# A change to a kernel

A Trainium2 kernel in raw Bass. Each change is traced through the code before it is run; then its result is given, and at the end why.

## The inputs

From the reference program:

~~~python
kernel_name = 'mk_decoder_postln_d2_seqx_r8_a44d4e'
~~~

The reference program's inputs, by name, type and shape:

~~~text
x: float32 [32, 128, 128]
ctx_1024: float32 [32, 128, 128]
mask_BxS2_bk0: bool [32, 128]
mask_Bx1xSxS2_ik1: int32 [32, 1, 128, 128]
L0_attn_Wk: float32 [128, 128]
L0_attn_Wv: float32 [128, 128]
L0_attn_Wr: float32 [128, 128]
L0_attn_Wo: float32 [128, 128]
L0_attn_spatial_decay: float32 [128]
L0_attn_spatial_first: float32 [128]
L0_attn_mix_k: float32 [128]
L0_attn_mix_v: float32 [128]
L0_attn_mix_r: float32 [128]
L0_xattn_sa_wq: float32 [128, 1024]
L0_xattn_sa_wk: float32 [128, 1024]
L0_xattn_sa_wv: float32 [128, 1024]
L0_xattn_sa_wo: float32 [1024, 128]
L0_xattn_sa_bo: float32 [128]
L0_xattn_ca_wq: float32 [128, 1024]
L0_xattn_ca_wk: float32 [128, 1024]
L0_xattn_ca_wv: float32 [128, 1024]
L0_xattn_ca_wo: float32 [1024, 128]
L0_xattn_ca_bo: float32 [128]
L0_xattn_ln1_g: float32 [128]
L0_xattn_ln1_b: float32 [128]
L0_xattn_ln2_g: float32 [128]
L0_xattn_ln2_b: float32 [128]
L0_xattn_ln3_g: float32 [128]
L0_xattn_ln3_b: float32 [128]
L0_xattn_fc1_w: float32 [128, 512]
L0_xattn_fc1_b: float32 [512]
L0_xattn_fc2_w: float32 [512, 128]
L0_xattn_fc2_b: float32 [128]
L0_ffn_norm_weight: float32 [128]
L0_ffn_gate_w: float32 [8, 128]
L0_ffn_w1: float32 [8, 256, 128]
L0_ffn_b1: float32 [8, 256]
L0_ffn_w2: float32 [8, 128, 256]
L0_ffn_b2: float32 [8, 128]
L1_attn_Wq: float32 [128, 128]
L1_attn_bq: float32 [128]
L1_attn_Wk: float32 [128, 128]
L1_attn_bk: float32 [128]
L1_attn_Wv: float32 [128, 128]
L1_attn_bv: float32 [128]
L1_attn_Wo: float32 [128, 128]
L1_attn_bo: float32 [128]
L1_xattn_Wq: float32 [128, 128]
L1_xattn_bq: float32 [128]
L1_xattn_Wk: float32 [128, 128]
L1_xattn_bk: float32 [128]
L1_xattn_Wv: float32 [128, 128]
L1_xattn_bv: float32 [128]
L1_xattn_Wo: float32 [128, 128]
L1_ffn_gate_w: float32 [8, 128]
L1_ffn_w1: float32 [8, 128, 448]
L1_ffn_w2: float32 [8, 448, 128]
L1_ffn_w3: float32 [8, 128, 448]
~~~

## The kernel

This version passes the check below. Parts that the changes do not touch are left out, as marked.

~~~python
from contextlib import ExitStack
import concourse.bass as bass
from concourse import mybir
F32 = mybir.dt.float32
BF16 = mybir.dt.bfloat16
ALU = mybir.AluOpType
ACT = mybir.ActivationFunctionType
AX = mybir.AxisListType
B, T, D = 32, 128, 128
NB = 4
NIT = B // NB
W = NB * T
BANK = 512
HEADS = 16
GH = 4
NG = NB * HEADS // GH
GB = HEADS // GH
INNER, DH0 = 1024, 64
DH1 = D // HEADS
# ... lines 20 to 33 left out
def done(n, per, k):
    value = n * per + (PRIME + k)
    return max(value, 1) if type(n) is int else value
def build(nc, ins, out):
    ctx = ExitStack()
    with ctx:
        def sb(name, shape, dt=F32):
            return ctx.enter_context(nc.sbuf_tensor(name, shape, dt))
        def sem(name):
            return ctx.enter_context(nc.semaphore(name))
        bank = [ctx.enter_context(nc.psum_tensor(f"bank{i}", [128, BANK], F32)) for i in range(8)]
        X = sb("X", [128, B, D])
        C = sb("C", [128, B, D])
        H = sb("H", [128, B, D])
        X4 = X[:].rearrange("p (i b) d -> p i (b d)", b=NB)
        C4 = C[:].rearrange("p (i b) d -> p i (b d)", b=NB)
        H4 = H[:].rearrange("p (i b) d -> p i (b d)", b=NB)
        ident = sb("ident", [128, 128])
        upper = sb("upper", [128, 128], BF16)
        headmask = sb("headmask", [128, HEADS])
        cosr = sb("cosr", [128, DH1])
        sinr = sb("sinr", [128, DH1])
        slot = sb("slot", [128, CAP])
        rank = sb("rank", [128, 8])
        half = sb("half", [128, NB])
        lneps = sb("lneps", [128, NB])
# ... lines 60 to 63 left out
        rows = {}
# ... lines 65 to 74 left out
        w_l1 = wsmall[:, 4 * D:8 * D]
# ... lines 76 to 89 left out
        res = sb("res", [128, NB, D])
        nrm = sb("nrm", [128, NB, D])
        xb = sb("xb", [128, W])
        xs = sb("xs", [128, W])
        cs = sb("cs", [128, W])
        stats = sb("stats", [128, NB1, 6])
        mv = sb("mv", [128, NB1, 2])
        var = sb("var", [128, NB1])
        rstd = sb("rstd", [128, NB1])
# ... lines 99 to 102 left out
        class Room:
            def __init__(self):
                self.at = 0
# ... lines 106 to 116 left out
        loaded = {k: sem("loaded_" + k) for k in ("consts", "x", "rwkv", "mix", "ctx", "small", "attention", "ff", "mask", "rows",
                                                  "moe1_w13", "moe1_w2")}
        setup_done = sem("setup_done")
        stage_end = sem("stage_end")
        stored = sem("stored")
        primed = {"pe": [], "act": [], "dve": [], "pool": [], "sp": []}
        def signal(name, producer):
            primed[producer].append(sem(name))
            return primed[producer][-1]
        class rk:
            fetched = signal("rk_fetched", "pool")
            xT_ready = signal("rk_xT_ready", "pe")
            xT_sb = signal("rk_xT_sb", "act")
            shift_sb = signal("rk_shift_sb", "act")
            kvr_ready = signal("rk_kvr_ready", "pe")
            exps = signal("rk_exps", "act")
# ... lines 133 to 135 left out
            res_sum = signal("rk_res_sum", "dve")
            stats = signal("rk_stats", "dve")
            rstd = signal("rk_rstd", "pool")
            normed = signal("rk_normed", "dve")
        class at:
            xT_ready = sem("at_xT_ready")
            xT_sb = sem("at_xT_sb")
            qk_ready = sem("at_qk_ready")
            qk_sb = sem("at_qk_sb")
            v_ready = sem("at_v_ready")
            v_sb = sem("at_v_sb")
            scores = sem("at_scores")
            maxes = sem("at_maxes")
            probs = sem("at_probs")
            scaled = sem("at_scaled")
            probsT = sem("at_probsT")
            probsT_sb = sem("at_probsT_sb")
            pv = sem("at_pv")
            heads_sb = sem("at_heads_sb")
            out_ready = sem("at_out_ready")
            xb_sb = sem("at_xb_sb")
            res_sum = sem("at_res_sum")
            stats = sem("at_stats")
            rstd = sem("at_rstd")
            normed = sem("at_normed")
            gained = sem("at_gained")
            affine = sem("at_affine")
        class ff:
            fetched = signal("ff_fetched", "pool")
            xT_ready = signal("ff_xT_ready", "pe")
            xT_sb = signal("ff_xT_sb", "act")
# ... lines 167 to 169 left out
            res_sum = signal("ff_res_sum", "dve")
            xb_sb = signal("ff_xb_sb", "pool")
            stats = signal("ff_stats", "dve")
            rstd = signal("ff_rstd", "pool")
            normed = signal("ff_normed", "dve")
            affine = signal("ff_affine", "pool")
        class g0:
            stats = signal("g0_stats", "dve")
            rstd = signal("g0_rstd", "pool")
            tokens = signal("g0_tokens", "dve")
# ... lines 180 to 183 left out
            gap = signal("g0_gap", "dve")
            gap_exp = signal("g0_gap_exp", "act")
            combine = signal("g0_combine", "dve")
        class m0:
            xT_ready = signal("m0_xT_ready", "pe")
            xT_sb = signal("m0_xT_sb", "act")
            bias = signal("m0_bias", "pe")
            up = signal("m0_up", "pe")
            gelu = signal("m0_gelu", "act")
            down = signal("m0_down", "pe")
            acc = signal("m0_acc", "dve")
            stats = signal("m0_stats", "dve")
# ... lines 196 to 219 stand in the diff
            mask_in_odd = signal("lx_mask_in_odd", "sp")
            mask_f = signal("lx_mask_f", "dve")
            proj_ready = signal("lx_proj_ready", "pe")
            proj_used = signal("lx_proj_used", "act")
            qblk = signal("lx_qblk", "pool")
            scores = signal("lx_scores", "pe")
            silu = signal("lx_silu", "act")
            masked = signal("lx_masked", "dve")
            pv = signal("lx_pv", "pe")
            heads_sb = signal("lx_heads_sb", "act")
            out_ready = signal("lx_out_ready", "pe")
            out_used = signal("lx_out_used", "dve")
            stats = signal("lx_stats", "dve")
            rstd = signal("lx_rstd", "pool")
            normed = signal("lx_normed", "dve")
        class g1:
            fetched = signal("g1_fetched", "pool")
            xT_ready = signal("g1_xT_ready", "pe")
            xT_sb = signal("g1_xT_sb", "act")
# ... lines 239 to 241 left out
            exps = signal("g1_exps", "act")
# ... lines 243 to 245 left out
        class m1:
# ... lines 247 to 260 left out
            res_sum = signal("m1_res_sum", "dve")
            stats = signal("m1_stats", "dve")
            rstd = signal("m1_rstd", "pool")
            normed = signal("m1_normed", "dve")
        def prime(eng, who):
            for s in primed[who]:
                eng.sem_inc(s, PRIME)
        def carry_wait(eng):
            if eng.engine == nc.gpsimd.engine:
                nc.gpsimd.tensor_tensor(carry[:, 0:1], carry[:, 1:2], carry[:, 1:2], ALU.add)
            else:
                nc.scalar.activation(carry[:, 2:3], carry[:, 1:2], ACT.Copy)
        def end_stage(eng, n):
            eng.drain().then_inc(stage_end, 1)
            eng.wait_ge(stage_end, 4 * (n + 1))
        def norm_stats(dve, stage, src, n):
            for b in range(n):
                nc.vector.bn_stats(stats[:, b, :], src[:, b, :])
            dve.drain()
            for b in range(n):
                last = nc.vector.bn_aggr(mv[:, b, :], stats[:, b, :])
            last.then_inc(stage.stats, 1)
        def fetch(pool, stage, pairs_, read, count):
            pool.drain()
            pool.wait_ge(read, count)
            carry_wait(pool)
            for dst, src in pairs_:
                last = nc.gpsimd.tensor_copy(dst[:, :], src)
            last.then_inc(stage.fetched, 1)
        def fetching(pool, fetch_, body, base=0):
# ... lines 291 to 295 left out
        def inv_std(pool, stage, n, eps, source):
            nc.gpsimd.tensor_tensor(var[:, 0:n], source, eps, ALU.add)
            pool.drain()
            nc.gpsimd.tensor_tensor(rstd[:, 0:n], var[:, 0:n], half[:, 0:1].to_broadcast([128, n]), ALU.pow)\
                .then_inc(stage.rstd, 1)
        def normalize(dve, stage, dst, src, n):
            for b in range(n):
                last = nc.vector.tensor_scalar(dst[:, b, :], src[:, b, :], mv[:, b, 0:1], rstd[:, b:b + 1],
                                               ALU.subtract, ALU.mult)
            last.then_inc(stage.normed, 1)
        def row4(name):
            return rows[name][:, :].unsqueeze(1).to_broadcast([128, NB, D])
        def by4(ap):
            return ap.rearrange("p (b d) -> p b d", b=NB)
# ... lines 310 to 410 left out
            def body(n):
                pool.wait_ge(rk.stats, done(n, 1, 1))
                inv_std(pool, rk, NB, lneps[:, 0:NB], mv[:, 0:NB, 1])
            fetching(pool, lambda n: fetch(pool, rk, [(xs, X4[:, n, :])], rk.xT_ready, done(n, 1, 0)), body)
        def steps():
            for n in range(-1, NG + 3):
                ot = (n - GB - 1) // GB if (n - GB - 1) % GB == 0 and n > GB else None
                wo = (n - GB - 2) // GB if (n - GB - 2) % GB == 0 and n > GB + 1 else None
                yield (n, n + 1 if n + 1 < NG else None, n if 0 <= n < NG else None,
                       n - 1 if 1 <= n <= NG else None, ot, wo)
# ... lines 421 to 426 left out
        S_BANK, PT_BANK, O_BANK, W_BANK = 0, 2, 4, 6
        def softmax_pe(pe, stage, n, scores, vaug, probs, probsT_sb, heads, headsT, wo, dh, wring, hook=None):
# ... lines 429 to 466 left out
            def __init__(self, pe, stage, per, first):
                self.pe, self.stage, self.per, self.first, self.count = pe, stage, per, first, 0
            def __call__(self, n):
                if self.count < 2:
                    self.first(n, self.count)
                else:
                    self.pe.wait_ge(self.stage.out_used, done(n, self.per, self.count - 1))
                self.count += 1
                return bank[W_BANK + (self.count - 1) % 2]
        def softmax_act(act, stage, n, nmax, probs, probsT_sb, hook=None):
            def exps(g):
                act.wait_ge(stage.maxes, done(n, NG, g + 1))
                act.wait_ge(stage.probsT, done(n, NG, g - 1))
                for h in range(GH):
                    last = nc.scalar.activation(probs[g % 2][:, h, :], bank[S_BANK + g % 2][:, h * T:(h + 1) * T],
                                                ACT.Exp, bias=nmax[:, g % 4, h:h + 1])
                last.then_inc(stage.probs, 1)
# ... lines 484 to 493 left out
        def softmax_dve(dve, stage, n, nmax, recip, heads, headsT, dh, out_per, xb_, hook=None):
# ... lines 495 to 551 left out
        UNITS = 2 * B
        def need(eng, s, count):
            if count > 0:
                eng.wait_ge(s, count)
# ... lines 556 to 562 left out
            def values(u):
                need(pe, at.xT_sb, u + 1)
                return w_att[unit(u)[0]], at_xT[u % 2][:, 0, :], at_xT[u % 2][:, unit(u)[0], :]
# ... lines 566 to 578 left out
            def turn(step, place, u, g):
                need(pe, at.scaled, 4 * u + g + 1)
                o = ring(step, place)
                for h in range(GH):
                    last = nc.tensor.transpose(o[:, h * T:(h + 1) * T], at_probs[:, g, h, :], ident[:])
                last.then_inc(at.probsT, 1)
# ... lines 585 to 619 left out
            def output(step, place, u):
                wo = w_att[unit(u)[0]][3]
                need(pe, at.heads_sb, 2 * u + 2)
                for t in range(NT0):
                    last = nc.tensor.matmul(ring(step, place)[:, 0:D], at_headsT[:, t, :], wo[:, t * D:(t + 1) * D],
                                            start=(t == 0), stop=(t == NT0 - 1))
                last.then_inc(at.out_ready, 1)
# ... lines 627 to 678 left out
            def exps(u, g):
                act.wait_ge(at.maxes, 4 * u + g + 1)
                need(act, at.probsT, 4 * u - 4 + g + 1)
                for h in range(GH):
                    last = nc.scalar.activation(at_probs[:, g, h, :], bank[g][:, h * T:(h + 1) * T], ACT.Exp,
                                                bias=at_nmax[:, g, h:h + 1], accum_out=at_den[:, g, h:h + 1])
                last.then_inc(at.probs, 1)
            def project(step, place, u, piece):
                act.wait_ge(at.qk_ready, 4 * u + piece + 1)
                dst = (at_q, at_k)[piece // 2][u % 2][:, 4 * (piece % 2):4 * (piece % 2) + 4, :]
                nc.scalar.activation(dst.rearrange("p t n -> p (t n)"), ring(step, place)[:, :], ACT.Copy,
                                     scale=DH0 ** -0.5 if piece < 2 else 1.0).then_inc(at.qk_sb, 1)
            def turned(step, place, u, g):
                act.wait_ge(at.probsT, 4 * u + g + 1)
                need(act, at.pv, 2 * u)
                nc.scalar.activation(at_probsT[:, g, :, :].rearrange("p h t -> p (h t)"), ring(step, place)[:, :],
                                     ACT.Copy).then_inc(at.probsT_sb, 1)
# ... lines 696 to 724 left out
            def heads(step, place, u, half):
                dve.wait_ge(at.pv, 2 * u + half + 1)
                need(dve, at.out_ready, u)
                nc.vector.tensor_copy(at_headsT[:, 4 * half:4 * half + 4, :].rearrange("p t n -> p (t n)"),
                                      ring(step, place)[:, :]).then_inc(at.heads_sb, 1)
            def greatest(u, g):
                dve.wait_ge(at.scores, 2 * u + g // 2 + 1)
                nc.vector.tensor_reduce(at_nmax[:, g, :], bank[g][:, :].rearrange("p (h t) -> p h t", h=GH),
                                        AX.X, ALU.max, negate=True).then_inc(at.maxes, 1)
# ... lines 734 to 777 left out
            def biased(u):
                a, b = unit(u)
                need(pool, at.res_sum, u - 1)
                if a == 1:
                    pool.wait_ge(at.affine, b + 1)
                nc.gpsimd.tensor_tensor(at_xb[u % 2], (X, H)[a][:, b, :], rows[("sa_bo", "ca_bo")[a]][:, :], ALU.add)\
                    .then_inc(at.xb_sb, 1)
# ... lines 785 to 958 left out
        def router0_act(act):
            L4 = g0_logits.rearrange("p (i b) e -> p i (b e)", b=NB)
            with act.Fori(0, NIT) as n:
# ... lines 962 to 968 left out
                nc.scalar.activation(L4[:, n, :], bank[1][:, 0:NB * E0], ACT.Copy).then_inc(g0.logits_sb, 1)
            act.wait_ge(g0.gap, PRIME + 1)
            nc.scalar.activation(g0_gap, g0_gap, ACT.Exp).then_inc(g0.gap_exp, 1)
# ... lines 972 to 978 left out
        def moe0_pe(pe):
            with pe.Fori(0, NIT) as n:
                pe.wait_ge(m0.xT_sb, done(n, 2, 1))
# ... lines 982 to 985 left out
                pe.wait_ge(m0.xT_sb, done(n, 2, 2))
# ... lines 987 to 989 left out
                last.then_inc(m0.bias, 1)
# ... lines 991 to 1009 left out
        def moe0_act(act):
            c4 = combine0.rearrange("p (i b) e -> p i (b e)", b=NB)
            with act.Fori(0, NIT) as n:
                act.drain()
                act.wait_ge(m0.down, done(n, E0, 0))
                carry_wait(act)
                act.drain()
                act.wait_ge(m0.acc, done(n, E0 + 1, 0))
                carry_wait(act)
                nc.scalar.activation(m0_tT[:, :], H4[:, n, :], ACT.Copy)
                nc.scalar.activation(m0_c.rearrange("p b e -> p (b e)"), c4[:, n, :], ACT.Copy)\
                    .then_inc(m0.xT_sb, 1)
                act.wait_ge(m0.xT_ready, done(n, 1, 1))
                nc.scalar.activation(m0_cT[:, :], bank[6][0:E0, :], ACT.Copy).then_inc(m0.xT_sb, 1)
                for k in range(E0 * NH0):
# ... lines 1025 to 1028 left out
                    nc.scalar.activation(m0_h[e % 2][:, t, :], bank[k % 4][:, :], ACT.Gelu,
                                         bias=cols["b1"][:, k:k + 1]).then_inc(m0.gelu, 1)
        def moe0_dve(dve):
            with dve.Fori(0, NIT) as n:
                dve.wait_ge(m0.bias, done(n, 1, 1))
                nc.vector.scalar_tensor_tensor(res[:].rearrange("p b d -> p (b d)"), X4[:, n, :], 2.0,
                                               bank[7][:, :], ALU.mult, ALU.add).then_inc(m0.acc, 1)
                dve.drain()
                for e in range(E0):
                    dve.wait_ge(m0.down, done(n, E0, e + 1))
                    for b in range(NB):
                        last = nc.vector.scalar_tensor_tensor(res[:, b, :], bank[4 + e % 2][:, b * D:(b + 1) * D],
                                                              m0_c[:, b, e:e + 1], res[:, b, :], ALU.mult, ALU.add)
                    last.then_inc(m0.acc, 1)
                    dve.drain()
                norm_stats(dve, m0, res, NB)
                dve.wait_ge(m0.rstd, done(n, 1, 1))
                normalize(dve, m0, by4(X4[:, n, :]), res, NB)
                dve.drain()
        def moe0_pool(pool):
            with pool.Fori(0, NIT) as n:
# ... lines 1050 to 1073 stand in the diff
            with eng.Fori(0, (NIT - 2) // 2) as i:
                body(i * 2 + 1, 1, True, True)
# ... lines 1076 to 1252 stand in the diff
        lx_mi = [r.take(NB, T).bitcast(mybir.dt.int32) for _ in range(2)]
        lx_mf = r.take(NB, T)
        lx_mT = [r.take(NB, T) for _ in range(2)]
        lx_q = [r.take(W) for _ in range(2)]
        lx_k = [r.take(W) for _ in range(2)]
        lx_v = [r.take(NB, D) for _ in range(2)]
        lx_qblk = [r.take(HEADS, T) for _ in range(2)]
        lx_w = [r.take(GH, T) for _ in range(3)]
        lx_heads = r.take(D)
        lx_headsT = r.take(D)
        NPROJX = 6
        def projx_pe(pe, n, k):
            if k == 2:
                pe.wait_ge(lx.mask_f, done(n, 1, 1))
            pe.wait_ge(lx.proj_used, done(n, NPROJX, k))
            o = bank[6]
            if k == 0:
                pe.wait_ge(lx.fetched, done(n, 1, 1))
            if k < 2:
                for b in range(NB):
                    last = nc.tensor.transpose(o[:, b * T:(b + 1) * T], (xs, cs)[k][:, b * D:(b + 1) * D], ident[:])
            elif k == 2:
                for b in range(NB):
                    last = nc.tensor.transpose(o[:, b * T:(b + 1) * T], lx_mf[:, b, :], ident[:])
            elif k < 5:
# ... lines 1278 to 1282 left out
            last.then_inc(lx.proj_ready, 1)
        def projx_act(act, n, s, k):
            dst = (lx_xT[:, :], lx_cT[:, :], lx_mT[s].rearrange("p b t -> p (b t)"), lx_q[s][:, :], lx_k[s][:, :],
                   lx_v[s].rearrange("p b d -> p (b d)"))[k]
            act.wait_ge(lx.proj_ready, done(n, NPROJX, k + 1))
            if k in (3, 4):
                bias = cols[("l1x_bq", "l1x_bk")[k - 3]]
                last = nc.scalar.activation(dst, bank[6][:, :], ACT.Identity, bias=bias[:, 0:1])
            else:
                last = nc.scalar.activation(dst, bank[6][:, :], ACT.Copy)
            last.then_inc(lx.proj_used, 1)
# ... lines 1294 to 1296 left out
        def stepsx():
            for n in range(-1, NG + 4):
                ot = (n - GB - 1) // GB if (n - GB - 1) % GB == 0 and n > GB else None
                wo = (n - GB - 2) // GB if (n - GB - 2) % GB == 0 and n > GB + 1 else None
                yield n, (n + 1 if n + 1 < NG else None), (n - 1 if 1 <= n <= NG else None), ot, wo
        PROJ_X = list(range(3, 3 + NPROJX))
        def attnx_pe(pe):
            def body(n, s, behind, ahead):
                used = 0
                for step, g_s, g_v, b_ot, b_wo in stepsx():
                    if g_s is not None:
# ... lines 1308 to 1310 left out
                        pe.wait_ge(lx.silu, done(n, NG, g_s - 1))
                        nc.tensor.matmul(bank[S_BANK + g_s % 2][:], lx_k[s][:, b * T:(b + 1) * T],
                                         lx_qblk[b % 2][:, (g_s % GB) * GH:(g_s % GB + 1) * GH, :]
                                         .rearrange("p h t -> p (h t)"), start=True, stop=True)\
                            .then_inc(lx.scores, 1)
                    if g_v is not None:
                        b = g_v // GB
                        pe.wait_ge(lx.masked, done(n, NG, g_v + 1))
                        if g_v % GB == 0:
                            pe.wait_ge(lx.heads_sb, done(n, 2 * NB, 2 * b - 2))
# ... lines 1321 to 1325 left out
                        last.then_inc(lx.pv, 1)
                    if b_ot is not None:
                        pe.wait_ge(lx.heads_sb, done(n, 2 * NB, 2 * b_ot + 1))
                        pe.wait_ge(lx.out_used, done(n, NB, b_ot))
                        nc.tensor.transpose(bank[7][:, 0:128], lx_heads[:, :], ident[:])\
                            .then_inc(lx.out_ready, 1)
# ... lines 1332 to 1338 left out
        def attnx_act(act):
            def body(n, s, behind, ahead):
# ... lines 1341 to 1360 left out
        def attnx_dve(dve):
# ... lines 1362 to 1369 left out
            def body(n, s, behind, ahead):
# ... lines 1371 to 1394 left out
            def first():
                mask(0, 0)
                v_bias(0, 0)
# ... lines 1398 to 1411 left out
            def first():
                fetchx(0)
                qblk(0, 0, 0, done(0, NG, 0))
# ... lines 1415 to 1648 left out
        def moe1_pool(pool):
            def inv(n):
                pool.wait_ge(m1.stats, done(n, 1, 1))
                inv_std(pool, m1, NB1, lneps[:, 0:1].to_broadcast([128, NB1]), mv[:, 0:NB1, 1])
            def body(n):
# ... lines 1654 to 1672 left out
        N_CONST, N_MIX, N_SMALL, N_FF, N_ROWS = 6, 5, 4, 6, len(rows) + len(cols) - 5
        @blk.sync
        def _(sp):
# ... lines 1676 to 1712 left out
            load(w_l1[:, 0:QKV], ins["l1_wqkv"], "small")
            load(w_l1[:, QKV:QKV + D], ins["l1_wo"], "small")
            load(w_l1x, ins["l1x_w"].rearrange("n c o -> c n o"), "small")
            load(gate1[:, :], ins["gate1"], "small")
# ... lines 1717 to 1724 left out
            for k, t in loaded.items():
# ... lines 1726 to 1729 left out
        def _(pool):
            prime(pool, "pool")
            nc.gpsimd.memset(half[:, :], -0.5)
            nc.gpsimd.memset(lneps[:, :], LN_EPS)
# ... lines 1734 to 1748 left out
            pool.wait_ge(loaded["x"], 16)
            rwkv_pool(pool)
            end_stage(pool, 0)
            end_stage(pool, 1)
            pool.wait_ge(loaded["rows"], 16 * N_ROWS)
            pool.wait_ge(loaded["consts"], 16 * N_CONST)
            pool.wait_ge(loaded["ctx"], 16)
            attention_pool(pool)
            end_stage(pool, 2)
            ffn_pool(pool)
            end_stage(pool, 3)
            router0_pool(pool)
# ... lines 1761 to 1769 stand in the diff
            end_stage(pool, 7)
            router1_pool(pool)
            end_stage(pool, 8)
            moe1_pool(pool)
        @blk.tensor
        def _(pe):
            prime(pe, "pe")
            pe.wait_ge(loaded["consts"], 16 * N_CONST)
            pe.wait_ge(loaded["x"], 16)
            pe.wait_ge(setup_done, 3)
            rwkv_pe(pe)
            end_stage(pe, 0)
            end_stage(pe, 1)
            pe.wait_ge(loaded["attention"], 16 * 8)
            pe.wait_ge(loaded["ctx"], 16)
            attention_pe(pe)
            end_stage(pe, 2)
            pe.wait_ge(loaded["ff"], 16 * N_FF)
# ... lines 1788 to 1793 left out
            pe.wait_ge(loaded["small"], 16 * N_SMALL)
# ... lines 1795 to 1800 left out
            pe.wait_ge(loaded["moe1_w13"], 32)
            pe.wait_ge(loaded["moe1_w2"], 16)
            moe1_pe(pe)
        @blk.scalar
        def _(act):
            prime(act, "act")
            act.wait_ge(loaded["mix"], 16 * N_MIX)
            act.wait_ge(setup_done, 1)
            nc.scalar.activation(rk_ewc, cols["decay"][:, :], ACT.Exp, scale=1.0 / T)
            nc.scalar.activation(rk_u, cols["first"][:, :], ACT.Copy, scale=1.0 / T)
            act.drain()
            nc.scalar.activation(rk_ew[:, :, 1:T], rk_ew[:, :, 1:T], ACT.Identity, bias=rk_ewc[:, 0:1])
# ... lines 1813 to 1816 left out
            act.wait_ge(loaded["rows"], 16 * N_ROWS)
# ... lines 1818 to 1833 left out
        def _(dve):
            prime(dve, "dve")
            dve.wait_ge(loaded["mix"], 16 * N_MIX)
            dve.wait_ge(loaded["rwkv"], 16)
            dve.wait_ge(setup_done, 1)
            dve.wait_ge(loaded["mask"], 64)
# ... lines 1840 to 1924 left out
~~~

## The check

Each version is built for the chip and then run in the instruction-level simulator with its race detector on. The run must end, and the outputs must be finite and agree with the reference within bounds. A version can fail by a data race, a semaphore race, a deadlock, NaN or inf, wrong values, a read of memory that it has not written, or a refusal by the build. The simulator fills memory that was never written with NaN and refuses most reads of bytes that still belong to an earlier tile.

## Change 1, to the kernel above

~~~diff
--- before.py
+++ after.py
@@ -196,24 +196,32 @@
             rstd = signal("m0_rstd", "pool")
             normed = signal("m0_normed", "dve")
         class l1:
-            fetched = signal("l1_fetched", "pool")
-            proj_ready = signal("l1_proj_ready", "pe")
-            proj_used = signal("l1_proj_used", "dve")
-            roped = signal("l1_roped", "pool")
-            kblk = signal("l1_kblk", "pool")
-            scores = signal("l1_scores", "pe")
-            maxes = signal("l1_maxes", "dve")
-            probs = signal("l1_probs", "act")
-            probsT = signal("l1_probsT", "pe")
-            probsT_sb = signal("l1_probsT_sb", "act")
-            pv = signal("l1_pv", "pe")
-            heads_sb = signal("l1_heads_sb", "dve")
-            out_ready = signal("l1_out_ready", "pe")
-            out_used = signal("l1_out_used", "dve")
-            xb_sb = signal("l1_xb_sb", "pool")
-            stats = signal("l1_stats", "dve")
-            rstd = signal("l1_rstd", "pool")
-            normed = signal("l1_normed", "dve")
+            tables = sem("l1_tables")
+            tables_ready = sem("l1_tables_ready")
+            tables_sb = sem("l1_tables_sb")
+            tables_w = sem("l1_tables_w")
+            turned = sem("l1_turned")
+            xT_sb = sem("l1_xT_sb")
+            recipT_sb = sem("l1_recipT_sb")
+            qk = sem("l1_qk")
+            turned_halves = sem("l1_turned_halves")
+            kblk = sem("l1_kblk")
+            scores = sem("l1_scores")
+            maxes = sem("l1_maxes")
+            probs = sem("l1_probs")
+            recips = sem("l1_recips")
+            probsT = sem("l1_probsT")
+            probsT_act = sem("l1_probsT_act")
+            probsT_dve = sem("l1_probsT_dve")
+            pv = sem("l1_pv")
+            heads_sb = sem("l1_heads_sb")
+            v = sem("l1_v")
+            v_sb = sem("l1_v_sb")
+            out_ready = sem("l1_out_ready")
+            xb_sb = sem("l1_xb_sb")
+            res_sum = sem("l1_res_sum")
+            stats = sem("l1_stats")
+            rstd = sem("l1_rstd")
         class lx:
             fetched = signal("lx_fetched", "pool")
             mask_in_even = signal("lx_mask_in_even", "sp")
@@ -1050,24 +1058,35 @@
                 pool.wait_ge(m0.stats, done(n, 1, 1))
                 inv_std(pool, m0, NB, lneps[:, 0:NB], mv[:, 0:NB, 1])
         r = Room()
-        l1_xT = r.take(W)
-        l1_qk = r.take(NB, 2 * D)
-        l1_c = r.take(NB, 2 * D)
-        l1_s = r.take(NB, 2 * D)
-        l1_rot = r.take(NB, 2 * D)
-        l1_q = [r.take(W) for _ in range(2)]
-        l1_k = [r.take(W) for _ in range(2)]
-        l1_v = [r.take(NB, HEADS, DH1 + 1) for _ in range(2)]
-        l1_kblk = [r.take(HEADS, T) for _ in range(2)]
-        l1_probs = [r.take(GH, T) for _ in range(2)]
-        l1_probsT = [r.take(GH, T) for _ in range(2)]
-        l1_heads = [r.take(D)] * 2
-        l1_headsT = r.take(1, 128)
-        l1_nmax = r.take(4, GH)
-        l1_recip = r.take(2, GH)
-        OUT1 = NB * 2
-        NPROJ1 = 1 + NB + 2
+        QUAD = 4
+        HD = DH1 // 2
+        l1_plain = r.take(4, D)
+        l1_turn = r.take(2, D)
+        l1_trig = r.take(4, T)
+        l1_bias = r.take(4)
+        l1_slot = r.take(QUAD)
+        l1_wturned = r.take(2, D)
+        l1_expand = r.take(D, parts=HEADS)
+        l1_xT = [r.take(T) for _ in range(3)]
+        l1_half = [r.take(2, 2, T) for _ in range(2)]
+        l1_qk = [r.take(2, T) for _ in range(2)]
+        l1_kblk = [r.take(QUAD, T) for _ in range(2)]
+        l1_v = [r.take(QUAD, D) for _ in range(3)]
+        l1_probs = [r.take(QUAD, QUAD, T) for _ in range(2)]
+        l1_probsT = [r.take(QUAD, QUAD, T) for _ in range(2)]
+        l1_nmax = [r.take(QUAD, QUAD) for _ in range(2)]
+        l1_den = [r.take(HEADS) for _ in range(2)]
+        l1_recip = [r.take(HEADS) for _ in range(2)]
+        l1_recipT = r.take(T, parts=HEADS)
+        l1_headsT = r.take(D)
+        l1_xb = [r.take(D) for _ in range(2)]
+        l1_res = [r.take(D) for _ in range(2)]
+        l1_stats = r.take(6)
+        l1_mv = [r.take(2) for _ in range(2)]
+        l1_var = r.take(1)
+        l1_rstd = [r.take(1) for _ in range(2)]
         QKV = 3 * D
+        TURNED_ON_DVE = 2
         def pairs(eng, first, body):
             first()
             body(0, 0, False, True)
@@ -1076,177 +1095,246 @@
                 body(i * 2 + 2, 0, True, True)
             body(NIT - 1, 1, True, False)
         STATS_STEP, NORM_STEP = 0, 3
-        PROJ_STEPS = [0, 1, 2, 3, 4, 10, 11]
-        def proj1_pe(pe, n, k):
-            if k > NB:
-                pe.wait_ge(l1.roped, done(n, 1, 1))
-            pe.wait_ge(l1.proj_used, done(n, NPROJ1, k))
-            o = bank[6]
-            if k == 0:
-                pe.wait_ge(l1.fetched, done(n, 1, 1))
-            if k == 0:
-                for b in range(NB):
-                    last = nc.tensor.transpose(o[:, b * T:(b + 1) * T], xs[:, b * D:(b + 1) * D], ident[:])
-            elif k <= NB:
-                b = k - 1
-                last = nc.tensor.matmul(o[:, 0:QKV], l1_xT[:, b * T:(b + 1) * T], w_l1[:, 0:QKV],
-                                        start=True, stop=True)
+        def ring1(b, g):
+            return bank[4 + (4 * b + g) % 2]
+        def turned1(eng, b, g):
+            if b < 0:
+                return
+            if g == TURNED_ON_DVE:
+                eng.wait_ge(l1.probsT_dve, b + 1)
             else:
-                j = k - NB - 1
-                for b in range(NB):
-                    last = nc.tensor.transpose(o[:, b * T:(b + 1) * T], l1_rot[:, b, j * D:(j + 1) * D], ident[:])
-            last.then_inc(l1.proj_ready, 1)
-        def proj1_dve(dve, n, s, k):
-            o = bank[6]
-            if k == 1:
-                dve.wait_ge(l1.roped, done(n, 1, 0))
-            dve.wait_ge(l1.proj_ready, done(n, NPROJ1, k + 1))
-            if k == 0:
-                last = nc.vector.tensor_copy(l1_xT[:, :], o[:, :])
-            elif k <= NB:
-                b = k - 1
-                nc.vector.tensor_tensor(l1_qk[:, b, :], o[:, 0:2 * D], rows["l1_bqkv"][:, 0:2 * D], ALU.add)
-                last = nc.vector.tensor_tensor(l1_v[s][:, b, :, 0:DH1],
-                                               o[:, 2 * D:3 * D].rearrange("p (h d) -> p h d", d=DH1),
-                                               rows["l1_bqkv"][:, 2 * D:3 * D].rearrange("p (h d) -> p h d", d=DH1),
-                                               ALU.add)
-            elif k == NB + 1:
-                last = nc.vector.tensor_scalar(l1_q[s][:, :], o[:, :], DH1 ** -0.5, None, ALU.mult)
-            else:
-                last = nc.vector.tensor_copy(l1_k[s][:, :], o[:, :])
-            last.then_inc(l1.proj_used, 1)
-        class OutRing1:
-            def __init__(self, pe, stage, per):
-                self.pe, self.stage, self.per, self.count = pe, stage, per, 0
-            def __call__(self, n):
-                self.pe.wait_ge(self.stage.out_used, done(n, self.per, self.count))
-                self.count += 1
-                return bank[7]
+                eng.wait_ge(l1.probsT_act, 3 * b + (0, 1, None, 2)[g] + 1)
         def attn1_pe(pe):
-            def body(n, s, behind, ahead):
-                def scores(g):
-                    b = g // GB
-                    if g % GB == 0:
-                        pe.wait_ge(l1.kblk, done(n, NB, b + 1))
-                    nc.tensor.matmul(bank[S_BANK + g % 2][:], l1_q[s][:, b * T:(b + 1) * T],
-                                     l1_kblk[b % 2][:, (g % GB) * GH:(g % GB + 1) * GH, :]
-                                     .rearrange("p h t -> p (h t)"), start=True, stop=True)\
-                        .then_inc(l1.scores, 1)
-                def hook(step):
-                    if ahead and step in PROJ_STEPS:
-                        proj1_pe(pe, n + 1, PROJ_STEPS.index(step))
-                softmax_pe(pe, l1, n, scores, l1_v[s], l1_probs, l1_probsT, l1_heads, l1_headsT,
-                           w_l1[:, QKV:QKV + D], DH1, OutRing1(pe, l1, OUT1), hook)
-            def first():
-                for k in range(NPROJ1):
-                    proj1_pe(pe, 0, k)
-            pairs(pe, first, body)
+            def tables():
+                pe.wait_ge(l1.tables, 1)
+                for k in range(4):
+                    nc.tensor.transpose(bank[4][:, k * T:(k + 1) * T], l1_plain[:, k, :], ident[:])
+                for k in range(2):
+                    nc.tensor.transpose(bank[5][:, k * T:(k + 1) * T], l1_turn[:, k, :], ident[:])
+                nc.tensor.transpose(bank[5][0:HEADS, 2 * T:3 * T], headmask[:, :], ident[:]).then_inc(l1.tables_ready, 1)
+            def tokens(t):
+                need(pe, l1.v_sb, min(t, B - 1) + 1)
+                need(pe, l1.res_sum, t - 1)
+                need(pe, l1.xT_sb, min(t + 2, B))
+                if t + 2 < B:
+                    last = nc.tensor.transpose(bank[7][:, 0:T], X[:, t + 2, :], ident[:])
+                if 1 <= t <= B:
+                    pe.wait_ge(l1.recips, t)
+                    last = nc.tensor.transpose(bank[7][0:HEADS, T:2 * T], l1_recip[(t - 1) % 2], ident[:])
+                last.then_inc(l1.turned, 1)
+            def project(b):
+                xT = l1_xT[b % 3]
+                pe.wait_ge(l1.xT_sb, b + 1)
+                need(pe, l1.turned_halves, b)
+                for k, w in enumerate((w_l1[:, 0:D], l1_wturned[:, 0, :], w_l1[:, D:2 * D], l1_wturned[:, 1, :])):
+                    last = nc.tensor.matmul(bank[6][:, k * T:(k + 1) * T], w, xT, start=True, stop=True)
+                last.then_inc(l1.qk, 1)
+            def score(b):
+                pe.wait_ge(l1.kblk, b + 1)
+                need(pe, l1.probs, QUAD * b)
+                for i in range(QUAD):
+                    p = 32 * i
+                    last = nc.tensor.matmul(bank[i][:, :], l1_qk[b % 2][p:p + 32, 0, :],
+                                            l1_kblk[b % 2][p:p + 32, :, :].rearrange("p s t -> p (s t)"),
+                                            start=True, stop=True)
+                last.then_inc(l1.scores, 1)
+            def turn(b, g):
+                pe.wait_ge(l1.probs, QUAD * b + g + 1)
+                turned1(pe, b - (g < 2), (g - 2) % 4)
+                for h in range(QUAD):
+                    last = nc.tensor.transpose(ring1(b, g)[:, h * T:(h + 1) * T], l1_probs[b % 2][:, g, h, :], ident[:])
+                last.then_inc(l1.probsT, 1)
+            def weigh(b):
+                turned1(pe, b, TURNED_ON_DVE)
+                turned1(pe, b, 3)
+                pe.wait_ge(l1.xT_sb, min(b + 3, B - 1) + 1)
+                pe.wait_ge(l1.recipT_sb, b + 1)
+                pe.wait_ge(l1.v_sb, b + 1)
+                for s in range(QUAD):
+                    for j in range(QUAD):
+                        nc.tensor.matmul(bank[7][32 * j:32 * j + 32, 0:T], l1_v[b % 3][:, s, 32 * j:32 * j + 32],
+                                         l1_probsT[b % 2][:, j, s, :], start=(s == 0), stop=(s == QUAD - 1),
+                                         skip_group_check=True)
+                nc.tensor.matmul(bank[7][:, T:2 * T], l1_expand, l1_recipT, start=True, stop=True).then_inc(l1.pv, 1)
+            def output(t):
+                if 1 <= t <= B:
+                    pe.wait_ge(l1.heads_sb, t)
+                    nc.tensor.matmul(bank[7][:, 0:D], l1_headsT, w_l1[:, QKV:QKV + D], start=True, stop=True)\
+                        .then_inc(l1.out_ready, 1)
+                if 0 <= t + 1 < B:
+                    if t < 1:
+                        pe.wait_ge(l1.xT_sb, t + 3)
+                    nc.tensor.matmul(bank[7][:, D:2 * D], l1_xT[(t + 1) % 3], w_l1[:, 2 * D:3 * D],
+                                     start=True, stop=True).then_inc(l1.v, 1)
+            tables()
+            pe.wait_ge(l1.tables_sb, 1)
+            pe.wait_ge(l1.tables_w, 1)
+            for t in range(-2, B + 1):
+                now = 0 <= t < B
+                if now:
+                    score(t)
+                if t >= 1:
+                    turn(t - 1, 3)
+                tokens(t)
+                if 0 <= t + 1 < B:
+                    project(t + 1)
+                if now:
+                    turn(t, 0)
+                if t >= 1:
+                    weigh(t - 1)
+                if now:
+                    turn(t, 1)
+                output(t)
+                if now:
+                    turn(t, 2)
         def attn1_act(act):
-            with act.Fori(0, NIT) as n:
-                softmax_act(act, l1, n, l1_nmax, l1_probs, l1_probsT)
+            def exps(b, g):
+                act.wait_ge(l1.maxes, QUAD * b + g + 1)
+                need(act, l1.probsT, QUAD * (b - 2) + g + 1)
+                for h in range(QUAD):
+                    last = nc.scalar.activation(l1_probs[b % 2][:, g, h, :], bank[g][:, h * T:(h + 1) * T], ACT.Exp,
+                                                bias=l1_nmax[b % 2][:, g, h:h + 1],
+                                                accum_out=l1_den[b % 2][:, QUAD * g + h:QUAD * g + h + 1])
+                last.then_inc(l1.probs, 1)
+            def turned(b, g):
+                act.wait_ge(l1.probsT, QUAD * b + g + 1)
+                need(act, l1.pv, b - 1)
+                nc.scalar.activation(l1_probsT[b % 2][:, g, :, :].rearrange("p h t -> p (h t)"), ring1(b, g)[:, :],
+                                     ACT.Copy).then_inc(l1.probsT_act, 1)
+            def tokens(t):
+                act.wait_ge(l1.turned, t + 3)
+                if t + 2 < B:
+                    nc.scalar.activation(l1_xT[(t + 2) % 3], bank[7][:, 0:T], ACT.Copy).then_inc(l1.xT_sb, 1)
+                if 1 <= t <= B:
+                    need(act, l1.pv, t - 1)
+                    nc.scalar.activation(l1_recipT, bank[7][0:HEADS, T:2 * T], ACT.Copy).then_inc(l1.recipT_sb, 1)
+            for t in range(-2, B + 1):
+                now = 0 <= t < B
+                if t >= 1:
+                    turned(t - 1, 3)
+                tokens(t)
+                if now:
+                    exps(t, 0)
+                    exps(t, 1)
+                    turned(t, 0)
+                    exps(t, 2)
+                    turned(t, 1)
+                    exps(t, 3)
         def attn1_dve(dve):
-            def body(n, s, behind, ahead):
-                def hook(step):
-                    if ahead and step - 1 in PROJ_STEPS:
-                        proj1_dve(dve, n + 1, 1 - s, PROJ_STEPS.index(step - 1))
-                    if behind and step == STATS_STEP:
-                        norm_stats(dve, l1, res, NB)
-                    if behind and step == NORM_STEP:
-                        norm1(n - 1)
-                softmax1_dve(dve, l1, n, l1_nmax, l1_recip, l1_heads, l1_headsT, hook)
-            def norm1(n):
-                dve.wait_ge(l1.rstd, done(n, 1, 1))
-                normalize(dve, l1, by4(X4[:, n, :]), res, NB)
-                dve.drain()
-            def first():
-                for k in range(NPROJ1):
-                    proj1_dve(dve, 0, 0, k)
-            pairs(dve, first, body)
-            norm_stats(dve, l1, res, NB)
-            norm1(NIT - 1)
-        def softmax1_dve(dve, stage, n, nmax, recip, heads, headsT, hook):
-            used = 0
-            for step, g_s, g_t, g_v, b_ot, b_wo in steps():
-                if g_s is not None:
-                    dve.wait_ge(stage.scores, done(n, NG, g_s + 1))
-                    nc.vector.tensor_reduce(nmax[:, g_s % 4, :],
-                                            bank[S_BANK + g_s % 2][:, :].rearrange("p (h t) -> p h t", h=GH),
-                                            AX.X, ALU.max, negate=True).then_inc(stage.maxes, 1)
-                hook(step)
-                if g_v is not None:
-                    dve.wait_ge(stage.pv, done(n, NG, g_v + 1))
-                    if g_v % GB == 0:
-                        b = g_v // GB
-                        dve.wait_ge(stage.out_ready, done(n, OUT1, b * 2 - 1 if b else 0))
-                    o = bank[O_BANK + g_v % 2][:, 0:GH * (DH1 + 1)].rearrange("p (h d) -> p h d", h=GH)
-                    nc.vector.reciprocal(recip[:, g_v % 2, :], o[:, :, DH1])
-                    dve.drain()
-                    q = g_v % GB
-                    nc.vector.tensor_tensor(
-                        heads[0][:, q * GH * DH1:(q + 1) * GH * DH1].rearrange("p (h d) -> p h d", h=GH),
-                        o[:, :, 0:DH1], recip[:, g_v % 2, :].unsqueeze(2).to_broadcast([128, GH, DH1]), ALU.mult)\
-                        .then_inc(stage.heads_sb, 1)
-                if b_ot is not None:
-                    dve.wait_ge(stage.out_ready, done(n, OUT1, used + 1))
-                    nc.vector.tensor_copy(headsT[:, 0, :], bank[7][:, 0:128]).then_inc(stage.out_used, 1)
-                    used += 1
-                if b_wo is not None:
-                    dve.wait_ge(stage.out_ready, done(n, OUT1, used + 1))
-                    if b_wo == 0:
-                        dve.wait_ge(stage.xb_sb, done(n, 1, 1))
-                    nc.vector.tensor_tensor(res[:, b_wo, :], bank[7][:, 0:D], xb[:, b_wo * D:(b_wo + 1) * D],
-                                            ALU.add).then_inc(stage.out_used, 1)
-                    used += 1
+            def greatest(b, g):
+                dve.wait_ge(l1.scores, b + 1)
+                nc.vector.tensor_reduce(l1_nmax[b % 2][:, g, :], bank[g][:, :].rearrange("p (h t) -> p h t", h=QUAD),
+                                        AX.X, ALU.max, negate=True).then_inc(l1.maxes, 1)
+            def recip(b):
+                dve.wait_ge(l1.probs, QUAD * (b + 1))
+                need(dve, l1.turned, b + 2)
+                nc.vector.reciprocal(l1_recip[b % 2], l1_den[b % 2]).then_inc(l1.recips, 1)
+            def turned(b):
+                dve.wait_ge(l1.probsT, QUAD * b + TURNED_ON_DVE + 1)
+                need(dve, l1.pv, b - 1)
+                nc.vector.tensor_copy(l1_probsT[b % 2][:, TURNED_ON_DVE, :, :].rearrange("p h t -> p (h t)"),
+                                      ring1(b, TURNED_ON_DVE)[:, :]).then_inc(l1.probsT_dve, 1)
+            def rope(b):
+                dve.wait_ge(l1.qk, b + 1)
+                need(dve, l1.kblk, b - 1)
+                for k in range(4):
+                    last = nc.vector.scalar_tensor_tensor(l1_half[b % 2][:, k // 2, k % 2, :],
+                                                          bank[6][:, k * T:(k + 1) * T], l1_bias[:, k:k + 1],
+                                                          l1_trig[:, k, :], ALU.add, ALU.mult)
+                last.then_inc(l1.turned_halves, 1)
+            def heads(b):
+                dve.wait_ge(l1.pv, b + 1)
+                need(dve, l1.out_ready, b)
+                nc.vector.tensor_copy(l1_headsT, bank[7][:, 0:T])
+                dve.drain()
+                nc.vector.tensor_tensor(l1_headsT, bank[7][:, T:2 * T], l1_headsT, ALU.mult).then_inc(l1.heads_sb, 1)
+            def values(b):
+                dve.wait_ge(l1.v, b + 1)
+                need(dve, l1.pv, b - 2)
+                for s in range(QUAD):
+                    spot = (l1_v[b % 3][:, s, :], bank[7][:, D:2 * D], rows["l1_bqkv"][:, 2 * D:3 * D])
+                    dst, src, bias = (ap.rearrange("p (j c) -> p j c", c=32)[:, :, DH1 * s:DH1 * (s + 1)] for ap in spot)
+                    last = nc.vector.tensor_tensor(dst, src, bias, ALU.add)
+                last.then_inc(l1.v_sb, 1)
+            def residual(b):
+                dve.wait_ge(l1.out_ready, b + 1)
+                dve.wait_ge(l1.xb_sb, b + 1)
+                nc.vector.tensor_tensor(l1_res[b % 2], bank[7][:, 0:D], l1_xb[b % 2], ALU.add).then_inc(l1.res_sum, 1)
+                dve.drain()
+                nc.vector.bn_stats(l1_stats, l1_res[b % 2])
+                dve.drain()
+                nc.vector.bn_aggr(l1_mv[b % 2], l1_stats).then_inc(l1.stats, 1)
+            def normal(b):
+                dve.wait_ge(l1.rstd, b + 1)
+                nc.vector.tensor_scalar(X[:, b, :], l1_res[b % 2], l1_mv[b % 2][:, 0:1], l1_rstd[b % 2][:, 0:1],
+                                        ALU.subtract, ALU.mult)
+            bias = rows["l1_bqkv"]
+            halves = [ap.rearrange("p (h g d) -> p h g d", g=2, d=HD) for ap in
+                      (bias[:, 0:D], bias[:, D:2 * D], l1_plain[:, 1, :], l1_plain[:, 3, :], l1_turn[:, 1, :])]
+            cos_, sin_ = (ap[:, 0:HD].unsqueeze(1).to_broadcast([128, HEADS, HD]) for ap in (cosr, sinr))
+            nc.vector.tensor_copy(l1_plain[:, 0, :], bias[:, 0:D])
+            nc.vector.tensor_copy(l1_plain[:, 2, :], bias[:, D:2 * D])
+            cos2 = l1_turn[:, 0, :].rearrange("p (h g d) -> p h g d", g=2, d=HD)
+            for g in range(2):
+                nc.vector.tensor_copy(halves[2][:, :, g, :], halves[0][:, :, 1 - g, :])
+                nc.vector.tensor_copy(halves[3][:, :, g, :], halves[1][:, :, 1 - g, :])
+                nc.vector.tensor_copy(cos2[:, :, g, :], cos_)
+                last = nc.vector.tensor_scalar(halves[4][:, :, g, :], sin_, 1.0 if g else -1.0, None, ALU.mult)
+            last.then_inc(l1.tables, 1)
+            nc.vector.tensor_reduce(l1_slot, headmask[:, :].rearrange("p (i s) -> p s i", s=QUAD), AX.X, ALU.max)
+            for v in l1_v:
+                nc.vector.memset(v, 0.0)
+            dve.wait_ge(l1.tables_ready, 1)
+            for k in range(4):
+                nc.vector.tensor_copy(l1_bias[:, k:k + 1], bank[4][:, k * T:k * T + 1])
+                nc.vector.tensor_scalar(l1_trig[:, k, :], bank[5][:, (k % 2) * T:(k % 2 + 1) * T],
+                                        DH1 ** -0.5 if k < 2 else 1.0, None, ALU.mult)
+            nc.vector.tensor_copy(l1_expand, bank[5][0:HEADS, 2 * T:3 * T]).then_inc(l1.tables_sb, 1)
             dve.drain()
+            for t in range(-1, B + 2):
+                now = 0 <= t < B
+                if 1 <= t <= B:
+                    recip(t - 1)
+                    turned(t - 1)
+                if now:
+                    greatest(t, 0)
+                    greatest(t, 1)
+                if 0 <= t + 1 < B:
+                    rope(t + 1)
+                if now:
+                    greatest(t, 2)
+                    greatest(t, 3)
+                if t >= 2:
+                    normal(t - 2)
+                if 1 <= t <= B:
+                    heads(t - 1)
+                    residual(t - 1)
+                if 0 <= t + 1 < B:
+                    values(t + 1)
         def attn1_pool(pool):
-            def rope(n):
-                pool.wait_ge(l1.proj_used, done(n, NPROJ1, 1 + NB))
-                pool.wait_ge(l1.proj_ready, done(n, NPROJ1, 0))
-                qk = l1_qk.rearrange("p b (h d) -> p (b h) d", d=DH1)
-                nh = NB * 2 * HEADS
-                c, s, o = (t.rearrange("p b (h d) -> p (b h) d", d=DH1) for t in (l1_c, l1_s, l1_rot))
-                nc.gpsimd.tensor_tensor(c, qk, cosr[:, :].unsqueeze(1).to_broadcast([128, nh, DH1]), ALU.mult)
-                nc.gpsimd.tensor_tensor(s, qk, sinr[:, :].unsqueeze(1).to_broadcast([128, nh, DH1]), ALU.mult)
+            def biased(b):
+                need(pool, l1.res_sum, b - 1)
+                nc.gpsimd.tensor_tensor(l1_xb[b % 2], X[:, b, :], rows["l1_bo"][:, :], ALU.add).then_inc(l1.xb_sb, 1)
+            def keys(b):
+                pool.wait_ge(l1.turned_halves, b + 1)
+                need(pool, l1.scores, b - 1)
+                nc.gpsimd.tensor_tensor(l1_qk[b % 2], l1_half[b % 2][:, :, 0, :], l1_half[b % 2][:, :, 1, :], ALU.add)
                 pool.drain()
-                m = DH1 // 2
-                nc.gpsimd.tensor_tensor(o[:, :, 0:m], c[:, :, 0:m], s[:, :, m:DH1], ALU.subtract)
-                nc.gpsimd.tensor_tensor(o[:, :, m:DH1], c[:, :, m:DH1], s[:, :, 0:m], ALU.add)\
-                    .then_inc(l1.roped, 1)
+                nc.gpsimd.tensor_tensor(l1_kblk[b % 2], l1_qk[b % 2][:, 1, :].unsqueeze(1).to_broadcast([128, QUAD, T]),
+                                        l1_slot[:, :].unsqueeze(2).to_broadcast([128, QUAD, T]), ALU.mult)\
+                    .then_inc(l1.kblk, 1)
+            def inv(b):
+                pool.wait_ge(l1.stats, b + 1)
+                nc.gpsimd.tensor_tensor(l1_var, l1_mv[b % 2][:, 1:2], lneps[:, 0:1], ALU.add)
                 pool.drain()
-            def kblk(n, s, b, free):
-                if b == 0:
-                    pool.wait_ge(l1.proj_used, done(n, NPROJ1, NPROJ1))
-                pool.wait_ge(l1.scores, free)
-                nc.gpsimd.tensor_tensor(l1_kblk[b % 2],
-                                        l1_k[s][:, b * T:(b + 1) * T].unsqueeze(1).to_broadcast([128, HEADS, T]),
-                                        headmask[:, :].unsqueeze(2).to_broadcast([128, HEADS, T]), ALU.mult)\
-                    .then_inc(l1.kblk, 1)
-            def body(n, s, behind, ahead):
-                if ahead:
-                    fetch1(n + 1)
-                kblk(n, s, 1, done(n, NG, 0))
+                nc.gpsimd.tensor_tensor(l1_rstd[b % 2], l1_var, half[:, 0:1], ALU.pow).then_inc(l1.rstd, 1)
                 pool.drain()
-                pool.wait_ge(l1.stats, done(n, 1, 0))
-                carry_wait(pool)
-                if behind:
-                    inv_std(pool, l1, NB, lneps[:, 0:NB], mv[:, 0:NB, 1])
-                nc.gpsimd.tensor_tensor(by4(xb[:, :]), by4(X4[:, n, :]), row4("l1_bo"), ALU.add)\
-                    .then_inc(l1.xb_sb, 1)
-                kblk(n, s, 2, done(n, NG, GB))
-                if ahead:
-                    rope(n + 1)
-                kblk(n, s, 3, done(n, NG, 2 * GB))
-                if ahead:
-                    kblk(n + 1, 1 - s, 0, done(n, NG, 3 * GB))
-            def fetch1(n):
-                fetch(pool, l1, [(xs, X4[:, n, :])], l1.proj_ready, done(n, NPROJ1, 1 - NPROJ1))
-            def first():
-                fetch1(0)
-                rope(0)
-                kblk(0, 0, 0, done(0, NG, 0))
-            pairs(pool, first, body)
-            pool.wait_ge(l1.stats, done(NIT, 1, 0))
-            inv_std(pool, l1, NB, lneps[:, 0:NB], mv[:, 0:NB, 1])
+            for t in range(-1, B + 1):
+                if 0 <= t + 1 < B:
+                    keys(t + 1)
+                    biased(t + 1)
+                if t >= 1:
+                    inv(t - 1)
         r = Room()
         lx_xT = r.take(W)
         lx_cT = r.take(W)
@@ -1761,9 +1849,13 @@
             end_stage(pool, 4)
             moe0_pool(pool)
             end_stage(pool, 5)
-            for v in l1_v:
-                nc.gpsimd.memset(v[:, :, :, DH1], 1.0)
-            pool.drain()
+            turned_w = [w.rearrange("p (n h g d) -> p n h g d", n=2, g=2, d=HD) for w in
+                        (l1_wturned.rearrange("p n d -> p (n d)"), w_l1[:, 0:2 * D])]
+            pool.wait_ge(loaded["small"], 16 * N_SMALL)
+            for n in range(2):
+                for g in range(2):
+                    last = nc.gpsimd.tensor_copy(turned_w[0][:, n, :, g, :], turned_w[1][:, n, :, 1 - g, :])
+            last.then_inc(l1.tables_w, 1)
             attn1_pool(pool)
             end_stage(pool, 6)
             attnx_pool(pool)
~~~

### Trace

1. Hunks.
- Hunk 1: the `l1` semaphores change from primed `signal` to 26 plain `sem`, starting at 0.
- Hunk 2: new Room layout (`l1_plain`, `l1_trig`, `l1_xT` ×3, `l1_v` ×3, `l1_den` and others), `QUAD = 4`, `HD = 4`.
- Hunk 3: the stage is unrolled per batch on PE, ACT, DVE and Pool. Scores use banks 0-3, `ring1` banks 4/5, the projection bank 6, and everything else bank 7.
- Hunk 4: the Pool memset of `l1_v` is replaced by four copies into `l1_wturned` after `loaded["small"]`.

2. Semaphores and space. Eight semaphores are added. The printed names total under the 256 on the core, of which some are reserved. The Room limit is in lines left out, so no space sum is formed. The largest old buffers (`l1_kblk` 2×2048, four of 1024) are gone.

3. Weights on DVE. `rows["l1_bqkv"]`, `cosr`, `headmask` were waited for in earlier stages, with `end_stage` between. Pool waits for `loaded["small"]` before reading `w_l1`. PE has `pe.wait_ge(loaded["small"], 16 * N_SMALL)`. Both reads are ordered.

4. Tables. DVE writes `l1_plain` and `l1_turn` in disjoint parts and increments `l1.tables` on the last. PE waits for it, then transposes into banks 4 and 5. DVE waits for `tables_ready`, PE for `tables_sb`. `l1_slot` and the `l1_v` memsets come before `dve.drain()`. Pool reads `l1_slot` after `turned_halves`, which follows that drain. PE reads `l1_v` after `v_sb`.

5. Row-tiled scores. Row tile i writes `bank[i]`, so the four tiles use four banks. Can ACT's `exps(b, g)` meet DVE's `greatest(b, g)` in one bank? ACT waits `maxes >= 4b+g+1`. `score(b)` waits `probs >= 4b`, which covers both readers of the previous batch.

6. Bank 7, t = -2. `tokens(-2)`: all three `need` counts are ≤ 0, so it transposes X[0] and `turned` = 1. ACT waits `turned >= 1`, copies, and `xT_sb` = 1. `output(-2)`: t+1 = -1, so nothing is issued.

7. Bank 7, t = -1. `tokens(-1)` needs `xT_sb >= 1`, transposes X[1], `turned` = 2. `output(-1)` waits `xT_sb >= 2` before writing columns D:2D, so ACT is out of the bank. DVE `values(0)` waits `v >= 1`.

8. Bank 7, t = 0. `tokens(0)` needs `v_sb >= 1` and `xT_sb >= 2`. `output(0)` waits `xT_sb >= 3`, which ACT's `tokens(0)` supplies. Closed by that wait.

9. Middle trip, t = 5.
- `tokens(5)` needs `v_sb >= 6` (`values(5)`), `res_sum >= 4` (`residual(3)`, which read the output of `output(4)`), `xT_sb >= 7`, `recips >= 5`. ACT's `recipT` copy from `tokens(4)` was awaited by `weigh(3)` (`recipT_sb >= 4`).
- `weigh(4)` waits `xT_sb >= 8` and `recipT_sb >= 5`, both ACT reads of `tokens(5)`.
- `heads(4)` waits `pv >= 5`. `output(5)` waits `heads_sb >= 5`.

10. Inside `output(t)`, 1 ≤ t ≤ 30, there are two matmuls into bank 7. The first writes 0:D and increments `out_ready`. The second writes D:2D and increments `l1.v`. DVE `residual(t-1)` waits only `out_ready >= t` and `xb_sb >= t`, then reads `bank[7][:, 0:D]`. Does anything hold that read back until the second matmul ends? At t = 1, DVE's earlier waits are `probs`, `turned >= 2`, `probsT`, `scores`, `qk`, `pv >= 1`. All name PE work before `output(1)`. `dve.wait_ge(l1.v, b + 1)` comes in `values(2)`, after `residual(0)`. `xb_sb >= 1` comes from `biased(0)`, issued at Pool's t = -1 and long done. PE does not wait either: `if t < 1` skips the only wait before the second matmul. So the TensorE write of bank 7 D:2D and the VectorE read of bank 7 0:D are unordered, on all 128 partitions. The Trainium skill, "PSUM — Partial Sum Buffer", states that two engines on one bank × quadrant collide even at disjoint columns. This is a bank conflict, on every trip from t = 1 to 30.

11. Is there a deadlock before t = 1?
- PE t = 0: `score(0)` needs `kblk >= 1`, from `keys(0)` ← `rope(0)` ← `project(0)` at t = -1. `project(1)` needs `turned_halves >= 1`. `turn(0,0)` needs `probs >= 1`. ACT first needs `turned >= 3`, given by `tokens(0)` earlier.
- ACT order is `exps 0, 1`, `turned(0,0)`, `exps 2`. DVE `rope(1)` needs `qk >= 2`, issued before the turns. `turn(0,2)` waits `probsT_act >= 1`, which ACT gives.
- t = 1: `score(1)` needs `probs >= 4` and `kblk >= 2`. `keys(1)` needs `rope(1)`. `turn(0,3)` waits `probsT_act >= 2`. `tokens(1)` needs `v_sb >= 2` and `recips >= 1`. `weigh(0)` needs `probsT_dve >= 1`, `probsT_act >= 3`, `xT_sb >= 4`. All are reachable, so `output(1)` is reached.

12. SBUF reuse.
- `l1_den[b%2]` is rewritten by `exps(b+2)`. It follows ACT's `tokens(b+2)`, which waits `turned`, and that followed `recips >= b+2`.
- `l1_nmax`: `greatest(b+2)` waits `scores`, which followed `probs >= 4(b+2)`.
- `l1_xT[(t+2)%3]` was last read by `output(t-2)`'s v matmul, and `tokens(t)` needs a later `v_sb`.
- `l1_res[b%2]`: `normal(b-2)` reads it, then the drain in `heads(b)` precedes `residual(b)`.
- `l1_mv[b%2]`: `inv(b-2)` is covered by `rstd` in `normal(b-2)`.
- `X[:, b]`: `normal(b)` follows `xb_sb >= b+1` and the chain from the transpose.
- `l1_stats` is separated by drains.
Each has an ordering line.

13. Ring banks. `ring1(b,g)` alternates 4/5 with g. `turn(b,g)` waits for the copy of the previous use: g=0 waits DVE's (b-1,2), g=1 waits ACT count 3(b-1)+3. ACT and DVE readers sit in a bank one at a time.

14. Last trips. `tokens(32)` needs `v_sb >= 32`, `xT_sb >= 32`, `recips >= 32`, all reachable totals. `turned` ends at 35, and ACT waits 35. In `output(31)` and `output(32)` only the first matmul is issued.

15. Operands. `heads` and `residual` take one PSUM input each. In `weigh`, the column tiles are in separate quadrants and each starts at s = 0. Output partition 32j+8s+d is head 4j+s, which matches `l1_probsT[:, j, s]`. Pool touches no PSUM.

16. Weighing. No build refusal, hang or unwritten read follows from the printed lines. The one unclosed fault is step 10: nothing orders the v matmul against `residual`'s read of bank 7, on any schedule, first at t = 1. The two touch disjoint bytes, so values could stay right if the detector tracked only addresses. The check counts a PSUM bank conflict as a race, so the forecast is failure by data race.

Verdict before the run: it fails with a data race (chance of passing: 22 in 100).

### Result

The version failed with a data race.

~~~text
PsumBankConflict: PSUM bank conflict (core 0): DVE READ(bank7) and the earlier PE WRITE(bank7) both use PSUM bank 7, partitions 0-31, and nothing orders them: the earlier instruction is PE instruction #6237 and engine DVE is only synchronized with PE instructions through #6236.
Prior Instruction I-9407 :  PE Matmult out=[dt.float32@bank7_set+128:[[512, 128], [1, 128]]] in=[dt.float32@wsmall_set+768:[[1536, 128], [1, 128]], dt.float32@work_set+1928:[[18000, 128], [1, 128]]] start_tensor_calc=True stop_tensor_calc=True tile_size=(128, 128) tile_position=(0, 0)  update:S[l1_v]++1
Current Instruction I-21323 : DVE TensorTensor wait:S[l1_xb_sb]>=1 out=[dt.float32@work_set+14952:[[18000, 128], [1, 128]]] in=[dt.float32@bank7_set:[[512, 128], [1, 128]], dt.float32@work_set+14696:[[18000, 128], [1, 128]]] op=AluOpType.add  update:S[l1_res_sum]++1
~~~

## Trying a fix

Step 10 found it: PE #6237 (I-9407, `l1_v`) writes bank 7 columns 128 to 255, while `residual(0)`, I-21323, is synchronized only through #6236. The read needs `l1.v` at `b + 3`, capped at `B`; waiting in `residual` keeps both PE matmuls together.

~~~diff
--- before.py
+++ after.py
@@ -1259,4 +1259,5 @@
             def residual(b):
                 dve.wait_ge(l1.out_ready, b + 1)
+                dve.wait_ge(l1.v, min(b + 3, B))
                 dve.wait_ge(l1.xb_sb, b + 1)
                 nc.vector.tensor_tensor(l1_res[b % 2], bank[7][:, 0:D], l1_xb[b % 2], ALU.add).then_inc(l1.res_sum, 1)
~~~

`output(b + 1)` issues the v matmul of batch `b + 2`, so `l1.v` then stands at `b + 3`; for b = 30 and 31 it stays at 32, which the cap allows. No PE wait lies between the two matmuls, so no cycle forms. The next write to bank 7, in `tokens(b + 2)`, already needs `res_sum >= b + 1`. The remaining risk is a later fault in values or in a stage that the conflict hid. Chance of passing: 87 in 100.

The patched version passed the check.

The run confirms that the added wait orders `residual` after the v matmul; the patched version was not run on a chip. The patch cures the fault and keeps the change whole. It gives up only the overlap of that read with the matmul, which the bank does not allow. In place of the patch, a PE wait for `l1.res_sum` at `t` before the v matmul in `output(t)` for t ≥ 1 would also separate them; no run tested it. Together with the patch it would deadlock, since `residual(t - 1)` would wait for that matmul.

## Why change 1 failed

The deciding rule is in the message and in the Trainium skill, "PSUM — Partial Sum Buffer": two engines must be ordered per bank × quadrant, even at disjoint columns. Before the change, `OutRing1` waited for `out_used` before each write to bank 7.

By the same page a chip raises `PSUM_COLLISION` (status 1004) when the two overlap, and the colliding read mostly returns wrong data; not run on a chip.

The trace in hindsight. Step 10 decided it, with the pair and the trip that the message reports. One phrase there is false: "All name PE work before `output(1)`". `l1.probs` is incremented by ACT in `exps`; `probs >= 4` still orders nothing after the second matmul, so the finding stands. The list of waits also omits `kblk >= 1` in `rope(2)`, which Pool gives in `keys(0)`, `tables_ready >= 1`, and `v >= 1` and `v >= 2` in `values(0)` and `values(1)`; none of them orders the second matmul of `output(1)` before the read. In step 1, "everything else bank 7" is false: `tables()` writes its transposes into banks 4 and 5, as step 4 says. The verdict does not rest on it.

The result settles the doubt of step 16: the detector tracks bank and partitions, not only addresses. Steps 2 and 3 rested on left-out lines: the Room limit, the unprinted semaphores, the earlier waits for `cosr` and `headmask`, and the place of PE's `loaded["small"]` wait relative to `attn1_pe`. The patched version passed with all of these unchanged.

To carry over. When a change packs several matmul outputs into column ranges of one PSUM bank, check that each ScalarE or VectorE access is ordered, directly or through other waits, against every matmul into the same bank × quadrant, not only against the matmul that produced its columns. Either the access comes after an increment that covers the matmul, or the matmul comes after one that covers the access.
